# A change to a kernel

A Trainium2 kernel in Tile. Each change is traced through the code before it is run; then its result is given, and at the end why.

## The inputs

From the reference program:

~~~python
kernel_name = 'mk_adj_preln_d4_adj_64_1af81e'
~~~

The reference program's inputs, by name, type and shape:

~~~text
x: float32 [4096, 64]
adj: float32 [4096, 4096]
L0_gnn_r: float32 [1]
L0_gnn_w_att: float32 [128, 1]
L0_gnn_b_att: float32 [1]
L1_gnn_W: float32 [128, 64]
L1_gnn_b: float32 [64]
L2_gnn_W: float32 [2, 128, 64]
L3_gnn_weight: float32 [64, 64]
L3_gnn_bias: float32 [64]
~~~

## The kernel

This version passes the check below. Parts that the changes do not touch are left out, as marked.

~~~python
from contextlib import ExitStack
import concourse.bass as bass
import concourse.tile as tile
from concourse import mybir
from concourse._compat import with_exitstack
F32 = mybir.dt.float32
BF16 = mybir.dt.bfloat16
FP8 = mybir.dt.float8e4
I16 = mybir.dt.int16
I32 = mybir.dt.int32
U32 = mybir.dt.uint32
AF = mybir.ActivationFunctionType
ALU = mybir.AluOpType
AX = mybir.AxisListType
P = 128
N = 4096
D = 64
NCH = N // P
QW = 1024
NQ = N // QW
NB = QW // 512
QCH = QW // P
GC = 2
# ... lines 24 to 30 left out
NOISE2 = 2e-13
RSQRT_MIN = 1e-26
MAX_NEIGH = 100
# ... lines 34 to 45 stand in the diff
    nc = tc.nc
    V, S, G, T = nc.vector, nc.scalar, nc.gpsimd, nc.tensor
    keep = ctx.enter_context(tc.tile_pool(name="keep", bufs=1))
    adjp = ctx.enter_context(tc.tile_pool(name="adjp", bufs=3))
    psum = ctx.enter_context(tc.tile_pool(name="psum", bufs=1, space=bass.MemoryType.PSUM))
    def mm_bank(name):
        return psum.tile([P, 512], F32, tag="mm", bufs=4, name=name)
    def acc_banks(q, name):
        return [psum.tile([P, 512], F32, tag=f"acc{NB * (q % 2) + b}", name=f"{name}{q}_{b}") for b in range(NB)]
    def load_adj(q, g, name):
        t = adjp.tile([P, GC, QW], F32, tag="adj", name=f"{name}_adj{q}_{g}")
# ... lines 57 to 64 left out
    batt_t = keep.tile([P, 1], F32, name="batt_t")
# ... lines 66 to 80 left out
    diff = keep.tile([P, P], F32, name="diff")
    G.iota(diff, pattern=[[1, P]], base=0, channel_multiplier=-1, allow_small_or_imprecise_dtypes=True)
    ident = keep.tile([P, P], F32, name="ident")
    V.tensor_scalar(ident, diff, 0.0, None, op0=ALU.is_equal)
# ... lines 85 to 103 left out
    def layernorm_relu(pool, h, name):
        st = pool.tile([P, NCH], F32, tag="ln_st", name=f"{name}_st")
# ... lines 106 to 111 left out
        var = pool.tile([P, NCH], F32, tag="ln_v", name=f"{name}_v")
        sum_d(var, sq)
        V.tensor_scalar(var, var, 1.0 / D, LN_EPS, op0=ALU.mult, op1=ALU.add)
        _, inv = root(pool, var, NCH, name)
# ... lines 116 to 139 left out
    with tc.tile_pool(name="l0", bufs=1) as l0:
# ... lines 141 to 151 left out
        c_t, c2_t, m2c_t, kap_t = scalar("c_t"), scalar("c2_t"), scalar("m2c_t"), scalar("kap_t")
# ... lines 153 to 159 left out
        V.tensor_scalar(kap_t, c_t, MIN_NORM, T_SMALL2, op0=ALU.mult, op1=ALU.max)
        rc_t, irc_t = root(l0, c_t, 1, "rc")
        x2, beta, clipb, right = small("x2"), small("beta"), small("clipb"), small("right")
        floor = small("floor")
        with tc.tile_pool(name="l0s", bufs=1) as l0s:
# ... lines 165 to 180 left out
            la = l0s.tile([P, NCH], F32, name="la")
# ... lines 182 to 188 left out
            att = l0s.tile([P, NCH], F32, name="att")
            V.tensor_mul(att, la, lb)
            V.tensor_scalar_mul(att, att, 0.5)
            left = l0s.tile([P, NCH], F32, name="left")
# ... lines 193 to 266 left out
        def finish(q, acc):
            vt = l0w.tile([D + 1, QW], F32, tag="vt", bufs=1, name=f"vt{q}")
            for b in range(NB):
                S.copy(vt[:, b * 512 : (b + 1) * 512], acc[b][: D + 1, :])
            for m in range(QCH // 4):
                pt = mm_bank(f"vut{q}_{m}").rearrange("p (k d) -> p k d", k=4)
                for k in range(4):
                    col = (4 * m + k) * P
                    T.transpose(pt[:, k, : D + 1], vt[:, col : col + P], ident[: D + 1, : D + 1])
                n = q * QCH + 4 * m
                S.copy(vu[:, n : n + 4, :], pt[:, :, : D + 1])
        steps = [(q, g) for q in range(NQ) for g in range(NG)]
        state, lefts, accs = {}, {}, {}
        with tc.tile_pool(name="l0w", bufs=2) as l0w:
# ... lines 281 to 284 left out
                        lefts[q] = l0w.tile([P, QW], F32, tag="left", name=f"left{q}")
# ... lines 286 to 301 left out
        with tc.tile_pool(name="l0e", bufs=1) as l0e:
# ... lines 303 to 305 left out
            sup = l0e.tile([P, NCH, D], F32, name="sup")
# ... lines 307 to 392 left out
        _, inr = root(lw, nr, QCH, f"nr{q}")
# ... lines 394 to 434 left out
    tri_f = keep.tile([P, P], F32, name="tri_f")
    tri = keep.tile([P, P], BF16, name="tri")
    fill_f = keep.tile([P, P], F32, name="fill_f")
    fill = keep.tile([P, P], BF16, name="fill")
# ... lines 439 to 442 left out
    for q in range(NQ):
        acc = acc_banks(q, "l3")
        cnt = [mm_bank(f"cnt{q}_{b}") for b in range(NB)]
# ... lines 446 to 490 left out
def neighbours(ctx, tc, x_in, x, sh, adj_t, adj8, a8, over):
    nc = tc.nc
    V, S, G, T = nc.vector, nc.scalar, nc.gpsimd, nc.tensor
    l0 = ctx.enter_context(tc.tile_pool(name="l0", bufs=1))
    l0w = ctx.enter_context(tc.tile_pool(name="l0w", bufs=2))
    l0e = ctx.enter_context(tc.tile_pool(name="l0e", bufs=1))
    strm = ctx.enter_context(tc.tile_pool(name="strm", bufs=3))
    dram = ctx.enter_context(tc.tile_pool(name="dram0", bufs=1, space=bass.MemoryType.DRAM))
    psum = ctx.enter_context(tc.tile_pool(name="psum0", bufs=1, space=bass.MemoryType.PSUM))
    def block(name):
        return l0w.tile([P, 8, D], F32, tag="block", bufs=4, name=name)
    def load(b, v):
        a = strm.tile([P, 4, 512], F32, tag="a", name=f"a0_{b}_{v}")
        nc.sync.dma_start(
            a, adj_t[v * 4 * P : (v + 1) * 4 * P, b * 512 : (b + 1) * 512].rearrange("(c p) i -> p c i", p=P)
        )
        return a
# ... lines 508 to 538 stand in the diff
    twoc_t, negc_t, two_t = scalar("twoc_t"), scalar("negc_t"), scalar("two_t")
    V.memset(two_t, 2.0)
    V.tensor_mul(c_t, sh.r_t, sh.r_t)
    V.reciprocal(c_t, c_t)
    V.tensor_mul(c2_t, c_t, c_t)
    V.tensor_scalar_mul(m2c_t, c_t, -2.0)
    V.tensor_scalar_mul(twoc_t, c_t, 2.0)
    V.tensor_scalar_mul(negc_t, c_t, -1.0)
    V.tensor_scalar(kap_t, c_t, MIN_NORM, T_SMALL2, op0=ALU.mult, op1=ALU.max)
    rc_t, irc_t = sh.root(l0, c_t, 1, "rc")
    def bc(a, n):
        return a[:, :, None].to_broadcast([P, a.shape[1], n])
    def inv_root(a, n, name):
        y = l0e.tile([P, n], F32, tag=f"ir_y{n}", name=f"{name}_y")
        e = l0e.tile([P, n], F32, tag=f"ir_e{n}", name=f"{name}_e")
# ... lines 554 to 561 left out
        V.scalar_tensor_tensor(y, e, 5.0, y, op0=ALU.add, op1=ALU.mult)
# ... lines 563 to 566 left out
    def drain(gen):
        try:
            while True:
                next(gen)
        except StopIteration as end:
            return end.value
# ... lines 573 to 579 stand in the diff
    none = l0.tile([1, TW], F32, name="none")
    V.memset(none, 0.0)
    nc.scalar.dma_start(rows_d[0:1, :], none)
    def row(name):
        return l0.tile([P, NCH], F32, name=name)
# ... lines 585 to 591 stand in the diff
            V.tensor_reduce(st[:, rows_of(m)], x[:, rows_of(m), :], AX.X, ALU.add)
            V.tensor_scalar_mul(st[:, rows_of(m)], st[:, rows_of(m)], 1.0 / D)
            cen, sq = l0w.tile([P, 8, D], F32, tag="cen", bufs=4, name=f"cen{m}"), block(f"sq{m}")
            V.tensor_sub(cen, x[:, rows_of(m), :], bc(st[:, rows_of(m)], D))
            S.activation(sq, cen, AF.Square)
            V.tensor_reduce(var[:, rows_of(m)], sq, AX.X, ALU.add)
            cens.append(cen)
        V.tensor_scalar(var, var, 1.0 / D, LN_EPS, op0=ALU.mult, op1=ALU.add)
        _, inv = sh.root(l0, var, NCH, "ln0")
        for m in range(NQ):
            beside()
            V.tensor_mul(cens[m], cens[m], bc(inv[:, rows_of(m)], D))
            S.activation(h[:, rows_of(m), :], cens[m], AF.Relu)
            sq, sr = block(f"sqx{m}"), block(f"sqr{m}")
# ... lines 606 to 613 stand in the diff
        V.tensor_mul(tcl, pn, iv)
        V.tensor_scalar(tcl, tcl, rc_t, T_MAX, op0=ALU.mult, op1=ALU.min)
        V.tensor_scalar_add(y1, tcl, 1.0)
        S.activation(la, y1, AF.Ln)
        S.activation(lb, y1, AF.Ln, scale=-1.0, bias=two_t)
        V.tensor_scalar(iv, iv, irc_t, 0.5, op0=ALU.mult, op1=ALU.mult)
        V.scalar_tensor_tensor(tcl, y1, -1.0, tcl, op0=ALU.add, op1=ALU.subtract)
        V.tensor_copy(tab[:, :, D + 1], x2)
# ... lines 622 to 652 stand in the diff
            if b < EARLY:
                S.copy(a8[b][:, 4 * at : 4 * at + 4, :], a, saturate=False)
            else:
# ... lines 656 to 711 stand in the diff
            yield 0.4
            V.scalar_tensor_tensor(cand[:, :, lev, :], wi, NCH * 2.0**-23, wf, op0=ALU.mult, op1=ALU.add)
# ... lines 714 to 792 stand in the diff
            return l0e.tile([P, nk, ns], F32, tag=f"{tag}{nk}_{ns}", name=f"{tag}{name}")
        xj, right, floor = e_g[:, :, :, D + 1], e_g[:, :, :, D + 2], e_g[:, :, :, D + 3]
        den, gap, pr, y, e, w = (tile_(t) for t in ("den", "gap", "pr", "y", "e", "w"))
        V.tensor_scalar(gap, se, m2c_t, None, op0=ALU.mult)
        V.tensor_mul(den, xj, x2i)
        yield 0.4
        V.scalar_tensor_tensor(den, den, c2_t, gap, op0=ALU.mult, op1=ALU.add)
        V.tensor_add(pr, xj, x2i)
        yield 0.4
        V.tensor_scalar(den, den, 1.0, MIN_NORM, op0=ALU.add, op1=ALU.max)
        V.scalar_tensor_tensor(pr, pr, c_t, gap, op0=ALU.mult, op1=ALU.add)
        yield 0.4
        V.tensor_add(w, right, lf)
        S.activation(w, w, AF.Sigmoid)
        V.scalar_tensor_tensor(gap, den, kap_t, pr, op0=ALU.mult, op1=ALU.max)
# ... lines 808 to 818 left out
        V.scalar_tensor_tensor(y, e, 5.0, y, op0=ALU.add, op1=ALU.mult)
        yield 0.2
        V.scalar_tensor_tensor(gap, y, 0.375, gap, op0=ALU.mult, op1=ALU.mult)
# ... lines 822 to 827 left out
        S.activation(e, den, AF.Ln, scale=-1.0, bias=two_t)
        yield 0.2
        V.scalar_tensor_tensor(den, den, -1.0, gap, op0=ALU.add, op1=ALU.subtract)
        V.tensor_sub(pr, pr, e)
        yield 0.4
        V.scalar_tensor_tensor(pr, den, -2.0, pr, op0=ALU.mult, op1=ALU.add)
# ... lines 834 to 894 stand in the diff
        def fblock(name):
# ... lines 896 to 916 stand in the diff
        V.tensor_sub(sup, sup, t)
        yield 1.4
        t = fblock("s")
        S.activation(t, sup, AF.Square)
        t2 = fblock("h")
        V.tensor_mul(t2, sup, hh)
# ... lines 923 to 927 left out
        iun = yield from inv_root(a, nk, f"un{g}_{k0}")
        V.tensor_mul(a, a, iun)
        V.reciprocal(den, cb)
        V.scalar_tensor_tensor(a, a, rc_t, den, op0=ALU.mult, op1=ALU.mult)
        S.activation(f, a, AF.Tanh)
        yield 0.5
        V.scalar_tensor_tensor(f, f, irc_t, iun, op0=ALU.mult, op1=ALU.mult)
# ... lines 935 to 939 left out
        V.tensor_scalar(a, xy, twoc_t, 1.0, op0=ALU.mult, op1=ALU.add)
# ... lines 941 to 943 left out
        V.scalar_tensor_tensor(den, den, c2_t, a, op0=ALU.mult, op1=ALU.add)
        V.scalar_tensor_tensor(a, y2, c_t, a, op0=ALU.mult, op1=ALU.add)
# ... lines 946 to 969 left out
        ien = yield from inv_root(y2, nk, f"en{g}_{k0}")
# ... lines 971 to 977 left out
        V.tensor_mul(t, hh, bc(a, D))
        V.tensor_mul(sup, sup, bc(f, D))
        yield 1.4
# ... lines 981 to 1055 stand in the diff
    V, S, G, T = nc.vector, nc.scalar, nc.gpsimd, nc.tensor
    ident, diff, b1_t, b3_t, wab, w3_t, root = sh.ident, sh.diff, sh.b1_t, sh.b3_t, sh.wab, sh.w3_t, sh.root
    def over_d(a, n=NCH):
        return a[:, :, None].to_broadcast([P, n, D])
    def along_d(w, n=NCH):
        return w[:, None, :].to_broadcast([P, n, D])
    def sum_d(out_, a):
        V.tensor_reduce(out_, a, AX.X, ALU.add)
    GR = 8
    res = ctx.enter_context(tc.tile_pool(name="res", bufs=1))
    lw = ctx.enter_context(tc.tile_pool(name="lw", bufs=2))
    psum = ctx.enter_context(tc.tile_pool(name="psum2", bufs=1, space=bass.MemoryType.PSUM))
    for b in range(EARLY, NR):
        a8.append(res.tile([P, NCH, 512], FP8, name=f"a8_{b}"))
        nc.sync.dma_start(a8[b].bitcast(BF16), adj8[b])
    base = res.tile([P, NCH, D], F32, name="base")
    idb = res.tile([P, P], BF16, name="idb")
    V.tensor_copy(idb, ident)
    y3s = [res.tile([P, NCH, 3 * D + 2], BF16, name=f"y3_{s}") for s in "ab"]
    def bank(tag, name, bufs=2):
        return psum.tile([P, 512], F32, tag=tag, bufs=bufs, name=name)
# ... lines 1077 to 1082 left out
    def weigh(m, h, y3, w, name, bias=None):
# ... lines 1084 to 1094 left out
        else:
            pus = [bank("u", f"{name}_u{m}_{s}").rearrange("p (k e) -> p k e", k=4) for s in range(2)]
            for k in range(GR):
                half = slice(k % 2 * D, k % 2 * D + D)
# ... lines 1099 to 1117 left out
    def product(y3, cols, name, made, tail, order, done, beside, itself=False):
        first = [c for m in made[:-1] for c in range(m * GR, m * GR + GR)]
        last = range(made[-1] * GR, made[-1] * GR + GR)
        for at, m in enumerate(order):
            agg = lw.tile([P, GR, D], F32, tag="agg", bufs=3, name=f"{name}_agg{m}")
            accs = {}
            def part(k, chunks):
# ... lines 1125 to 1128 left out
                for c in chunks:
                    T.matmul(
                        acc, a8[n // 4][:, c, n % 4 * P : (n % 4 + 1) * P], y3[:, c, :cols],
                        start=(c == first[0] and k % 2 == 0), stop=(c == last[-1] and not itself),
                        skip_group_check=True,
                    )
            def end(k):
                if itself:
                    n = m * GR + k
                    T.matmul(
                        accs[k // 2][:, k % 2, :cols], idb, y3[:, n, :cols], start=False, stop=True,
                        skip_group_check=True,
# ... lines 1141 to 1143 left out
            if at == 0:
                for k in range(GR):
                    part(k, first)
                tail()
                for k in range(GR):
                    part(k, last)
                    end(k)
                continue
            for k in range(GR):
                part(k, first)
                part(k, last)
                end(k)
                if k == 5:
                    beside(order[at - 1])
# ... lines 1158 to 1163 stand in the diff
            weigh(m, ln_group(m, "ln1"), y3s[0], both(0), "l1", bias=b1_t)
        dgs = {}
        def l1_done(m, k2, acc, agg):
# ... lines 1167 to 1177 left out
            V.tensor_add(z, z, base[:, rows, :])
# ... lines 1179 to 1184 left out
            _, inr = root(lw, nr, GR, f"nr{m}")
# ... lines 1186 to 1195 left out
        def hop(m, k2, acc, agg):
            pair = agg[:, 2 * k2 : 2 * k2 + 2, :]
            joined(acc, pair)
            V.tensor_add(pair, pair, base[:, m * GR + 2 * k2 : m * GR + 2 * k2 + 2, :])
# ... lines 1200 to 1205 left out
        product(
            y3s[1], 3 * D, "l2a", up, lambda: weigh(NQ - 1, hs[NQ - 1], y3s[1], both(1), "l2"), up, hop, second_y
# ... lines 1208 to 1211 left out
                hs[m] = ln_group(m, "ln3")
                V.tensor_add(x[:, group(m), :], x[:, group(m), :], along_d(b3_t, GR))
        def third_y(m):
# ... lines 1215 to 1230 stand in the diff
                T.matmul(
                    accs[k // 2][:, k % 2, : 3 * D], wts[k // 4][:, (k % 4) * P : (k % 4 + 1) * P].bitcast(BF16),
                    y3[:, c, : 3 * D], start=(c == NCH - 1 and k % 2 == 0), stop=(c == 0), skip_group_check=True,
                )
        for q in range(NQ):
            accs = [bank("acc", f"l3_acc{q}_{k}", bufs=4).rearrange("p (k e) -> p k e", k=2) for k in range(4)]
            cnt = [bank("t" if b else "u", f"cnt{q}_{b}") for b in range(2)]
            pend = None
            for c in reversed(range(NCH)):
                head_, last = c == NCH - 1, c == 0
                masks = [a8[2 * q + b][:, c, :] for b in range(2)]
                for b in range(2):
                    T.matmul(cnt[b], tri, masks[b], start=head_, stop=last, skip_group_check=True)
                wts = [lw.tile([P, 512], I16, tag=f"wt{b}", bufs=3, name=f"wt{q}_{c}_{b}") for b in range(2)]
                if pend is not None:
# ... lines 1246 to 1262 left out
class Shared:
    def __init__(self, ctx, tc, x_in, r_in, w_att, b_att, w1, b1, w2, w3, b3):
        nc = tc.nc
        self.nc = nc
        keep = ctx.enter_context(tc.tile_pool(name="keep", bufs=1))
# ... lines 1268 to 1270 left out
        self.batt_t = keep.tile([P, 1], F32, name="batt_t")
        nc.scalar.dma_start(self.batt_t, b_att[None, :].to_broadcast([P, 1]))
        self.wl_t = keep.tile([P, D], F32, name="wl_t")
# ... lines 1274 to 1279 left out
        for half in (slice(0, D), slice(D, P)):
# ... lines 1281 to 1288 left out
        self.diff = keep.tile([P, P], F32, name="diff")
# ... lines 1290 to 1292 left out
        self.ident = keep.tile([P, P], F32, name="ident")
        nc.vector.tensor_scalar(self.ident, self.diff, 0.0, None, op0=ALU.is_equal)
    def root(self, pool, a, n, name):
        V, S = self.nc.vector, self.nc.scalar
# ... lines 1297 to 1306 left out
    def ln_group(self, pool, xx, h, name, block=None):
        V, S = self.nc.vector, self.nc.scalar
        st = pool.tile([P, 8], F32, tag="ln_st", name=f"{name}_st")
        if block is None:
            def block(k):
                return pool.tile([P, 8, D], F32, tag="ln_b", name=k)
# ... lines 1313 to 1317 left out
        var = pool.tile([P, 8], F32, tag="ln_v", name=f"{name}_v")
        V.tensor_reduce(var, sq, AX.X, ALU.add)
        V.tensor_scalar(var, var, 1.0 / D, LN_EPS, op0=ALU.mult, op1=ALU.add)
        _, inv = self.root(pool, var, 8, name)
# ... lines 1322 to 1324 left out
def tile_gnn_stack(ctx: ExitStack, tc: tile.TileContext, x_in, adj_t, r_in, w_att, b_att, w1, b1, w2, w3, b3, out):
    nc = tc.nc
    flag = ctx.enter_context(tc.tile_pool(name="flag", bufs=1))
    over = flag.tile([P, 1], F32, name="over")
    over_i = flag.tile([1, 1], I32, name="over_i")
    with ExitStack() as quick:
# ... lines 1331 to 1334 left out
        sh = Shared(quick, tc, x_in, r_in, w_att, b_att, w1, b1, w2, w3, b3)
        with ExitStack() as first:
            neighbours(first, tc, x_in, sh.x, sh, adj_t, adj8, a8, over)
        with tc.tile_pool(name="psumf", bufs=1, space=bass.MemoryType.PSUM) as pf:
# ... lines 1339 to 1349 left out
def kernel(x, adj, L0_gnn_r, L0_gnn_w_att, L0_gnn_b_att, L1_gnn_W, L1_gnn_b, L2_gnn_W, L3_gnn_weight, L3_gnn_bias):
# ... lines 1351 to 1367 left out
    for name, a in given.items():
        a = np.ascontiguousarray(a)
        arrays[f"in_{name}"] = a
        args.append(nc.dram_tensor(f"in_{name}", a.shape, mybir.dt.from_np(a.dtype), kind="ExternalInput").ap())
# ... lines 1372 to 1376 left out
~~~

## The check

Each version is built for the chip and then run in the instruction-level simulator with its race detector on. The run must end, and the outputs must be finite and agree with the reference within bounds. A version can fail by a data race, a semaphore race, a deadlock, NaN or inf, wrong values, a read of memory that it has not written, or a refusal by the build. The simulator fills memory that was never written with NaN and refuses most reads of bytes that still belong to an earlier tile. Tile gives a tile its slot at its first write; tiles of one tag take their slots in the order in which the code first writes them, while other ready work may be reordered; a deadlock over slots is found when the kernel is built.

## Change 1, to the kernel above

~~~diff
--- before.py
+++ after.py
@@ -34,12 +34,11 @@
 UNIT = 2.0**7
 UNIT_F = 2.0**23
 NW = N // 16
-NS = 7
-GRP = 8
-SUP = 16
-NO = 12
+NS = 4
+LB = 4
+NO = 4
 DQ = D + 1
-TW = D + 4
+TW = D + 5
 NR = N // 512
 EARLY = 3
 def general(ctx, tc, x_in, adj_t, r_in, w_att, b_att, w1, b1, w2, w3, b3, out):
@@ -508,31 +507,40 @@
     nc.sync.dma_start(x, x_in)
     pidx = l0.tile([P, 1], I32, name="pidx")
     G.iota(pidx, pattern=[[0, 1]], base=0, channel_multiplier=1)
-    p32_f = l0.tile([P, 1], F32, name="p32_f")
-    G.iota(p32_f, pattern=[[0, 1]], base=0, channel_multiplier=NCH, allow_small_or_imprecise_dtypes=True)
-    io16 = l0.tile([P, SUP], F32, name="io16")
-    G.iota(io16, pattern=[[1, SUP]], base=1, channel_multiplier=0, allow_small_or_imprecise_dtypes=True)
-    word_b = l0.tile([1, NCH, 8], BF16, name="word_b")
-    G.iota(word_b, pattern=[[1, NCH], [NCH, 8]], base=0, channel_multiplier=0, allow_small_or_imprecise_dtypes=True)
-    ones1 = l0.tile([1, P], BF16, name="ones1")
-    V.memset(ones1, 1.0)
-    noff = l0.tile([P, SUP, 16], F32, name="noff")
+    io = l0.tile([P, 512], F32, name="io")
+    G.iota(io, pattern=[[1, 512]], base=1, channel_multiplier=0, allow_small_or_imprecise_dtypes=True)
+    noff = l0.tile([P, LB, 16], F32, name="noff")
     G.iota(
-        noff, pattern=[[2 * N, SUP], [0, 16]], base=1 - 127 * NCH, channel_multiplier=0,
+        noff, pattern=[[2 * N, LB], [0, 16]], base=1 - 127 * NCH, channel_multiplier=0,
         allow_small_or_imprecise_dtypes=True,
     )
     pr_i = l0.tile([P, 1], I32, name="pr_i")
     pc_i = l0.tile([P, 1], I32, name="pc_i")
     pc_f = l0.tile([P, 1], F32, name="pc_f")
+    p_f = l0.tile([P, 1], F32, name="p_f")
     cc = l0.tile([P, 8], F32, name="cc")
-    wpack = l0.tile([P, 8], BF16, name="wpack")
+    wpack = l0.tile([P, 16, P + 8], BF16, name="wpack")
+    V.memset(wpack, 0.0)
+    V.tensor_copy(p_f, pidx)
     V.tensor_scalar(pr_i, pidx, 15, None, op0=ALU.bitwise_and)
     V.tensor_scalar(pc_i, pidx, 4, None, op0=ALU.logical_shift_right)
     V.tensor_scalar_add(pc_f, pc_i, 1.0)
-    V.tensor_scalar(cc, io16[:, :8], pc_f, None, op0=ALU.is_equal)
+    V.tensor_scalar(cc, io[:, :8], pc_f, None, op0=ALU.is_equal)
     V.tensor_scalar(pr_i, pr_i, 127 + 8, None, op0=ALU.add)
     V.tensor_scalar(pr_i, pr_i, 23, None, op0=ALU.logical_shift_left)
-    V.tensor_scalar_mul(wpack, cc, pr_i.bitcast(F32))
+    V.tensor_scalar(wpack[:, :, :8], cc[:, None, :].to_broadcast([P, 16, 8]), pr_i.bitcast(F32), None, op0=ALU.mult)
+    wflat = wpack.rearrange("p j w -> p (j w)")
+    num = l0.tile([P, 2], F32, name="num")
+    V.tensor_scalar(pr_i, pidx, 7, 5, op0=ALU.bitwise_and, op1=ALU.logical_shift_left)
+    V.tensor_scalar(pc_i, pidx, 3, None, op0=ALU.logical_shift_right)
+    V.tensor_add(num[:, 0:1], pr_i, pc_i)
+    V.tensor_scalar_add(num[:, 1:2], num[:, 0:1], 16.0)
+    io4 = l0.tile([P, NO], F32, name="io4")
+    G.iota(io4, pattern=[[1, NO]], base=0, channel_multiplier=0, allow_small_or_imprecise_dtypes=True)
+    io128 = l0.tile([P, P], F32, name="io128")
+    V.tensor_scalar_add(io128, io[:, :P], -1.0)
+    before = l0.tile([P, P], BF16, name="before")
+    V.tensor_scalar(before, sh.diff, 0.0, None, op0=ALU.is_gt)
     def scalar(name):
         return l0.tile([P, 1], F32, name=name)
     c_t, c2_t, m2c_t, kap_t = scalar("c_t"), scalar("c2_t"), scalar("m2c_t"), scalar("kap_t")
@@ -573,7 +581,6 @@
     tab = l0.tile([P, NCH, TW], F32, name="tab")
     h = tab[:, :, :D]
     x2 = l0.tile([P, NCH], F32, name="x2")
-    left = l0.tile([P, NCH], F32, name="left")
     beta = l0.tile([P, NCH], F32, name="beta")
     clipb = l0.tile([P, NCH], F32, name="clipb")
     rows_d = dram.tile([N + 1, TW], F32, name="rows_d")
@@ -585,7 +592,7 @@
     def rows_of(m):
         return slice(8 * m, 8 * m + 8)
     def row_stage(beside):
-        st, var, right = row("st"), row("var"), row("right")
+        st, var, right, left = row("st"), row("var"), row("right"), row("left")
         cens = []
         for m in range(NQ):
             beside()
@@ -606,8 +613,8 @@
             S.activation(sq, h[:, rows_of(m), :], AF.Square)
             G.tensor_mul(sr, h[:, rows_of(m), :], sh.wr_t[:, None, :].to_broadcast([P, 8, D]))
             V.tensor_reduce(x2[:, rows_of(m)], sq, AX.X, ALU.add)
+            G.tensor_mul(cens[m], h[:, rows_of(m), :], sh.wl_t[:, None, :].to_broadcast([P, 8, D]))
             V.tensor_reduce(right[:, rows_of(m)], sr, AX.X, ALU.add)
-            G.tensor_mul(cens[m], h[:, rows_of(m), :], sh.wl_t[:, None, :].to_broadcast([P, 8, D]))
         pn, tcl, y1, la, lb = row("pn"), row("tcl"), row("y1"), row("la"), row("lb")
         V.tensor_scalar_max(pn, x2, MIN_NORM)
         iv = drain(inv_root(pn, NCH, "att"))
@@ -622,31 +629,24 @@
         V.tensor_scalar(tab[:, :, D], x2, c_t, 1.0, op0=ALU.mult, op1=ALU.add)
         V.tensor_scalar_mul(pn, x2, c_t)
         V.tensor_scalar(tab[:, :, D + 3], pn, NOISE2, RSQRT_MIN, op0=ALU.mult, op1=ALU.add)
+        for m in range(NQ):
+            V.tensor_reduce(left[:, rows_of(m)], cens[m], AX.X, ALU.add)
         V.tensor_sub(la, la, lb)
         V.scalar_tensor_tensor(la, tcl, -2.0, la, op0=ALU.mult, op1=ALU.add)
         V.tensor_mul(la, la, iv)
         V.tensor_mul(tab[:, :, D + 2], right, la)
+        V.tensor_mul(left, left, la)
+        V.tensor_scalar_add(tab[:, :, D + 4], left, sh.batt_t)
         nc.scalar.dma_start(rows_d[1:, :].rearrange("(p n) w -> p n w", p=P), tab)
-        return la, cens
-    def row_rest(att, cens):
-        for m in range(NQ):
-            V.tensor_reduce(left[:, rows_of(m)], cens[m], AX.X, ALU.add)
-        V.tensor_mul(left, left, att)
-        V.tensor_scalar_add(left, left, sh.batt_t)
+    def row_rest():
         V.tensor_scalar(beta, x2, negc_t, 1.0, op0=ALU.mult, op1=ALU.add)
         V.tensor_scalar_max(clipb, beta, MIN_NORM)
     keys = {}
     def pack(u):
         b, part = divmod(u, 2)
         if part == 0:
-            keys[b] = l0w.tile([P, 4, NW], F32, tag="keys", bufs=3, name=f"keys{b}")
-        pk = psum.tile([P, 4, 16, 8], F32, tag="k", bufs=2, name=f"pk{u}")
-        chunks = slice(part * 16, part * 16 + 16)
-        T.matmul(
-            pk.rearrange("p k j w -> p k (j w)"), ones1,
-            word_b[:, None, chunks, :].rearrange("p k j w -> p k (j w)").to_broadcast([1, 4, 128]),
-            start=True, stop=False, skip_group_check=True,
-        )
+            keys[b] = [psum.tile([P, 2, NW], F32, tag="k", bufs=2, name=f"keys{b}_{s}") for s in range(2)]
+        pk = psum.tile([P, 512], F32, tag="pk", bufs=2, name=f"pk{u}")
         for v in range(4):
             at = part * 4 + v
             a = load(b, at)
@@ -656,56 +656,53 @@
                 f8 = strm.tile([P, 4, 512], FP8, tag="f8", name=f"f8_{b}_{at}")
                 S.copy(f8, a, saturate=False)
                 nc.scalar.dma_start(adj8[b][:, 4 * at : 4 * at + 4, :], f8.bitcast(BF16))
-            bits = a.bitcast(BF16).rearrange("p j (k i b) -> p j k i b", k=4, b=2)
+            bits = a.bitcast(BF16).rearrange("p j (i b) -> p j i b", b=2)
             for j in range(4):
-                for k in range(4):
-                    T.matmul(
-                        pk[:, k, 4 * v + j, :], bits[:, j, k, :, 1], wpack,
-                        start=False, stop=(v == 3 and j == 3), skip_group_check=True,
-                    )
+                w = 4 * v + j
+                T.matmul(
+                    pk, wflat[:, w * P : (w + 1) * P], bits[:, j, :, 1], start=(w == 0), stop=(w == 15),
+                )
             if v < 3:
                 yield
-        S.copy(keys[b][:, :, part * 128 : part * 128 + 128], pk.rearrange("p k j w -> p k (j w)"))
+        kt = l0w.tile([P, 512], F32, tag="kt", name=f"kt{u}")
+        S.activation(kt, pk, AF.Identity, bias=num[:, part : part + 1])
+        for k in range(LB):
+            T.transpose(
+                keys[b][k // 2][:, k % 2, part * P : part * P + P], kt[:, k * P : (k + 1) * P], sh.ident
+            )
         yield
-    LB = 4
     flags = l0.tile([P, NR, 4], F32, name="flags")
     V.memset(flags, 0.0)
     idx = [l0.tile([P, LB, NS], U32, name=f"idx{b}") for b in range(NR)]
-    ovx = [l0.tile([P, NO], U32, name=f"ovx{v}") for v in range(2)]
-    own = [l0.tile([P, NO], U32, name=f"own{v}") for v in range(2)]
-    mks = [l0.tile([P, NO], F32, name=f"mk{v}") for v in range(2)]
-    rems = {}
+    ovx = [l0.tile([P, NO], U32, name=f"ovx{b}") for b in range(NR)]
+    own = [l0.tile([P, NO], U32, name=f"own{b}") for b in range(NR)]
+    spots = {}
     def lists(nb):
-        sup, k0 = divmod(nb * LB, SUP)
-        nl = LB
         def tile_(tag, shape, dt=F32):
             return l0e.tile([P] + shape, dt, tag=tag, name=f"{tag}_{nb}")
-        if k0 == 0:
-            rems[sup] = l0w.tile([P, SUP, 48], F32, tag="rem", name=f"rem{sup}")
-        rem = rems[sup]
-        k16 = tile_("k16", [nl, 16])
+        k16 = tile_("k16", [LB, 16])
         scr = tile_("scr", [NW])
-        for k in range(nl):
-            kk = keys[nb][:, k, :]
+        for k in range(LB):
+            kk = keys[nb][k // 2][:, k % 2, :]
             V.max(k16[:, k, :8], kk)
             V.match_replace(scr, k16[:, k, :8], kk, 0.0)
             V.max(k16[:, k, 8:], scr)
-            yield 1.25
+            yield 1.35
         V.tensor_reduce(flags[:, nb, 0:1], k16[:, :, 15], AX.X, ALU.max)
         V.tensor_scalar(flags[:, nb, 0:1], flags[:, nb, 0:1], 256.0, None, op0=ALU.is_ge)
         yield 0.3
-        ki, wi = tile_("ki", [nl, 16], I32), tile_("wi", [nl, 16], I32)
-        wf, vf = tile_("wf", [nl, 16]), tile_("vf", [nl, 16])
+        ki, wi = tile_("ki", [LB, 16], I32), tile_("wi", [LB, 16], I32)
+        wf, vf = tile_("wf", [LB, 16]), tile_("vf", [LB, 16])
         V.tensor_copy(ki, k16)
         V.tensor_scalar(wi, ki, NW - NCH, 4, op0=ALU.bitwise_and, op1=ALU.logical_shift_left)
-        V.tensor_add(wf, wi, noff[:, k0 : k0 + nl, :])
+        V.tensor_add(wf, wi, noff)
         yield 0.6
         V.tensor_scalar(wi, ki, NCH - 1, None, op0=ALU.bitwise_and)
         V.tensor_add(wf, wf, wi)
         V.tensor_scalar(wi, ki, 8, None, op0=ALU.logical_shift_right)
         V.tensor_copy(vf, wi)
         yield 0.8
-        cand = tile_("cand", [nl, 3, 16])
+        cand = tile_("cand", [LB, 3, 16])
         for lev in range(3):
             V.tensor_scalar(wi, vf.bitcast(I32), 0x7F800000, None, op0=ALU.bitwise_and)
             V.tensor_sub(vf, vf, wi.bitcast(F32))
@@ -714,79 +711,135 @@
             V.scalar_tensor_tensor(cand[:, :, lev, :], wi, 0.0, cand[:, :, lev, :], op0=ALU.is_gt, op1=ALU.mult)
             yield 0.5
         V.tensor_reduce(flags[:, nb, 1:2], vf, AX.XY, ALU.max)
-        j8 = tile_("j8", [nl, 8])
-        for k in range(nl):
+        j8 = tile_("j8", [LB, 8])
+        for k in range(LB):
             V.max(j8[:, k, :], cand[:, k].rearrange("p l w -> p (l w)"))
             if k % 2:
                 yield 0.4
-        ji = tile_("ji", [nl, NS], I32)
+        ji = tile_("ji", [LB, NS], I32)
         V.tensor_copy(ji, j8[:, :, :NS])
         V.tensor_scalar(ji, ji, 2 * N - 1, None, op0=ALU.bitwise_and)
         V.tensor_scalar_min(idx[nb], ji, N)
         yield 0.6
-        cr, rm = cand.rearrange("p k l w -> p k (l w)"), rem[:, k0 : k0 + nl, :]
-        V.tensor_tensor(rm, cr, j8[:, :, NS - 1 : NS].to_broadcast([P, nl, 48]), op=ALU.is_lt)
-        V.tensor_mul(rm, rm, cr)
-        yield 0.9
-        if k0 + nl < SUP:
-            return
-        ov = l0e.tile([P, 16], F32, tag="ov", name=f"ov{sup}")
-        ovm, of = (l0e.tile([P, NO], F32, tag=t, name=f"{t}{sup}") for t in ("ovm", "of"))
-        oi, oj = (l0e.tile([P, NO], I32, tag=t, name=f"{t}{sup}") for t in ("oi", "oj"))
+        gather_slots(nb)
+        rem = tile_("rem", [LB, 48])
+        cr = cand.rearrange("p k l w -> p k (l w)")
+        V.tensor_tensor(rem, cr, j8[:, :, NS - 1 : NS].to_broadcast([P, LB, 48]), op=ALU.is_lt)
+        V.tensor_mul(rem, rem, cr)
+        yield 0.8
+        ov, om = tile_("ov", [16]), tile_("om", [16])
         rf = rem.rearrange("p k w -> p (k w)")
         V.max(ov[:, :8], rf)
-        yield 1.0
         V.match_replace(rf, ov[:, :8], rf, 0.0)
-        yield 1.0
         V.max(ov[:, 8:], rf)
-        V.tensor_copy(flags[:, nb, 2:3], ov[:, NO : NO + 1])
+        yield 1.1
+        cnt, cnb, at0 = tile_("cnt", [1]), tile_("cnb", [1], BF16), tile_("at0", [1])
+        V.tensor_copy(flags[:, nb, 2:3], ov[:, 15:16])
+        V.tensor_scalar(om, ov, 0.0, None, op0=ALU.is_gt)
+        V.tensor_reduce(cnt, om, AX.X, ALU.add)
+        V.tensor_copy(cnb, cnt)
+        pb = psum.tile([P, 512], F32, tag="s", bufs=2, name=f"pb{nb}")
+        T.matmul(pb[:, :1], before, cnb, start=True, stop=True)
+        vi, lo = tile_("vi", [16], I32), tile_("lo", [16], I32)
+        V.tensor_copy(vi, ov)
+        V.tensor_scalar(lo, vi, 255, None, op0=ALU.bitwise_and)
+        V.tensor_scalar(vi, vi, 8, None, op0=ALU.logical_shift_right)
+        V.tensor_scalar_mul(om, om, p_f)
         yield 1.2
-        V.tensor_copy(oi, ov[:, :NO])
-        V.tensor_scalar(ovm, ov[:, :NO], 0.0, None, op0=ALU.is_gt)
-        V.tensor_scalar(oj, oi, 2 * N - 1, None, op0=ALU.bitwise_and)
-        yield 0.5
-        V.tensor_scalar_min(ovx[sup], oj, N)
-        V.tensor_scalar(oj, oi, 13, None, op0=ALU.logical_shift_right)
-        V.scalar_tensor_tensor(mks[sup], oj, 1.0, ovm, op0=ALU.add, op1=ALU.mult)
-        yield 0.5
-        V.tensor_scalar(of, mks[sup], p32_f, float(SUP * sup), op0=ALU.add, op1=ALU.add)
-        V.tensor_mul(of, of, ovm)
-        V.tensor_scalar_min(own[sup], of, float(N))
-        yield 0.5
-    es, s_e, es_o, hi_o, s_o, on_o, w_o = {}, {}, {}, {}, {}, {}, {}
+        V.tensor_copy(at0, pb[:, :1])
+        pi, ci = tile_("pi", [16], I32), tile_("ci", [16], I32)
+        pf, cf = tile_("pf", [16]), tile_("cf", [16])
+        V.tensor_scalar(pi, io128[:, :16], at0, None, op0=ALU.add)
+        V.tensor_scalar(ci, pi, 7, None, op0=ALU.logical_shift_right)
+        V.tensor_copy(cf, ci)
+        V.tensor_scalar(pi, pi, P - 1, None, op0=ALU.bitwise_and)
+        V.tensor_copy(pf, pi)
+        V.scalar_tensor_tensor(flags[:, nb, 3:4], cnt, float(1 - NO * P), at0, op0=ALU.add, op1=ALU.add)
+        V.tensor_scalar(flags[:, nb, 3:4], flags[:, nb, 3:4], 1.0, 0.0, op0=ALU.subtract, op1=ALU.max)
+        yield 1.2
+        there = tile_("there", [16, P], BF16)
+        V.tensor_tensor(there, io128[:, None, :].to_broadcast([P, 16, P]), bc(pf, P), op=ALU.is_equal)
+        yield 2.3
+        inc = tile_("inc", [16, NO])
+        what = tile_("what", [16, NO, 3], BF16)
+        V.tensor_tensor(inc, io4[:, None, :].to_broadcast([P, 16, NO]), bc(cf, NO), op=ALU.is_equal)
+        for e, part in enumerate((vi, lo, om)):
+            V.tensor_mul(what[:, :, :, e], inc, bc(part, NO))
+        pc = psum.tile([P, 512], F32, tag="s", bufs=2, name=f"pc{nb}")
+        for s in range(16):
+            T.matmul(
+                pc[:, : NO * 3], there[:, s, :], what[:, s, :, :].rearrange("p c e -> p (c e)"),
+                start=(s == 0), stop=(s == 15),
+            )
+        yield 0.9
+        pe = pc[:, : NO * 3].rearrange("p (c e) -> p c e", e=3)
+        got, ei, ti = tile_("got", [NO, 3]), tile_("ei", [NO], I32), tile_("ti", [NO], I32)
+        ef, rw = tile_("ef", [NO]), tile_("rw", [NO])
+        V.tensor_copy(got, pe)
+        V.scalar_tensor_tensor(ei, got[:, :, 0], 256.0, got[:, :, 1], op0=ALU.mult, op1=ALU.add)
+        V.tensor_scalar(ti, ei, 2 * N - 1, None, op0=ALU.bitwise_and)
+        V.tensor_scalar_min(ovx[nb], ti, N)
+        yield 0.7
+        V.tensor_scalar(ti, ei, 13, None, op0=ALU.logical_shift_right)
+        V.tensor_scalar(ef, ei, 0, None, op0=ALU.is_gt)
+        V.scalar_tensor_tensor(rw, got[:, :, 2], float(NCH), ti, op0=ALU.mult, op1=ALU.add)
+        V.scalar_tensor_tensor(rw, rw, float(1 + LB * nb), ef, op0=ALU.add, op1=ALU.mult)
+        V.tensor_scalar_min(own[nb], rw, float(N))
+        yield 0.9
+        gather_packed(nb)
+        V.scalar_tensor_tensor(rw, ti, float(P), got[:, :, 2], op0=ALU.mult, op1=ALU.add)
+        V.scalar_tensor_tensor(rw, rw, 1.0, ef, op0=ALU.add, op1=ALU.mult)
+        spot = l0w.tile([P, NO, 512], F32, tag="spot", name=f"spot{nb}")
+        spots[nb] = spot
+        yield 0.4
+        for c in range(NO):
+            V.tensor_scalar(spot[:, c, :], io, rw[:, c : c + 1], None, op0=ALU.is_equal)
+            yield 0.4
+    NE = LB * NS + NO
+    es, hi, s_e, x2e, lfe = {}, {}, {}, {}, {}
     def fetch(dst, at):
         G.indirect_dma_start(
             out=dst, out_offset=None, in_=rows_d, in_offset=bass.IndirectOffsetOnAxis(ap=at, axis=0)
         )
-    def gather(item):
-        kind, n = item
-        if kind == "tile":
-            g, k = divmod(n, GRP)
-            if k == 0:
-                es[g] = l0w.tile([P, GRP, NS, TW], F32, tag="es", name=f"es{g}")
+    def gather_slots(nb):
+        g, q = divmod(nb, 2)
+        if q == 0:
+            es[g] = l0w.tile([P, 2, NE, TW], F32, tag="es", name=f"es{g}")
+            hi[g] = l0w.tile([P, 2, NO, TW], F32, tag="hi", name=f"hi{g}")
+        for k in range(LB):
             for s in range(NS):
-                fetch(es[g][:, k, s, :], idx[n // LB][:, n % LB, s : s + 1])
-            return
-        es_o[n] = l0e.tile([P, NO, TW], F32, tag="es_o", name=f"es_o{n}")
-        hi_o[n] = l0e.tile([P, NO, TW], F32, tag="hi_o", name=f"hi_o{n}")
-        for s in range(NO):
-            fetch(es_o[n][:, s, :], ovx[n][:, s : s + 1])
-        for s in range(NO):
-            fetch(hi_o[n][:, s, :], own[n][:, s : s + 1])
-    def chunk(item):
-        kind, n = item
-        if kind == "tile":
-            g, k = divmod(n, GRP)
-            if k == 0:
-                s_e[g] = l0w.tile([P, GRP, NS], F32, tag="s_e", name=f"s_e{g}")
-            pd = block(f"pd{n}")[:, :NS, :]
-            V.tensor_mul(pd, es[g][:, k, :, :D], h[:, n, None, :].to_broadcast([P, NS, D]))
-            V.tensor_reduce(s_e[g][:, k, :], pd, AX.X, ALU.add)
-            return
-        s_o[n] = l0e.tile([P, 1, NO], F32, tag="s_o", name=f"s_o{n}")
-        pd = l0e.tile([P, NO, D], F32, tag="pd_o", name=f"pd_o{n}")
-        V.tensor_mul(pd, es_o[n][:, :, :D], hi_o[n][:, :, :D])
-        V.tensor_reduce(s_o[n][:, 0, :], pd, AX.X, ALU.add)
+                fetch(es[g][:, q, k * NS + s, :], idx[nb][:, k, s : s + 1])
+    def gather_packed(nb):
+        g, q = divmod(nb, 2)
+        for c in range(NO):
+            fetch(es[g][:, q, LB * NS + c, :], ovx[nb][:, c : c + 1])
+        for c in range(NO):
+            fetch(hi[g][:, q, c, :], own[nb][:, c : c + 1])
+    def chunk(nb):
+        g, q = divmod(nb, 2)
+        tiles = slice(LB * nb, LB * nb + LB)
+        if q == 0:
+            s_e[g] = l0w.tile([P, 2, NE], F32, tag="s_e", name=f"s_e{g}")
+            x2e[g] = l0w.tile([P, 2, NE], F32, tag="x2e", name=f"x2e{g}")
+            lfe[g] = l0w.tile([P, 2, NE], F32, tag="lfe", name=f"lfe{g}")
+        ns = LB * NS
+        pd = l0e.tile([P, NE, D], F32, tag="pd", name=f"pd{nb}")
+        e, own_ = es[g][:, q], hi[g][:, q]
+        V.tensor_mul(
+            pd[:, :ns, :].rearrange("p (k s) d -> p k s d", k=LB),
+            e[:, :ns, :D].rearrange("p (k s) d -> p k s d", k=LB),
+            h[:, tiles, None, :].to_broadcast([P, LB, NS, D]),
+        )
+        for dst, col in ((x2e, D + 1), (lfe, D + 4)):
+            S.copy(
+                dst[g][:, q, :ns].rearrange("p (k s) -> p k s", k=LB),
+                tab[:, tiles, col : col + 1].to_broadcast([P, LB, NS]),
+            )
+            S.copy(dst[g][:, q, ns:], own_[:, :, col])
+        yield 1.2
+        V.tensor_mul(pd[:, ns:, :], e[:, ns:, :D], own_[:, :, :D])
+        V.tensor_reduce(s_e[g][:, q, :], pd, AX.X, ALU.add)
+        yield 1.9
     def weights(se, e_g, x2i, lf, name):
         nk, ns = se.shape[1:]
         def tile_(tag):
@@ -834,61 +887,39 @@
         V.tensor_mul(w, w, pr)
         yield 0.4
         return w
-    def overflow(v):
-        tiles = slice(v * SUP, v * SUP + SUP)
-        on = l0e.tile([P, NO, SUP], F32, tag="on", name=f"on{v}")
-        lo = l0e.tile([P, NO, SUP], F32, tag="lo", name=f"lo{v}")
-        lf = l0e.tile([P, NO], F32, tag="lf", name=f"lf{v}")
-        V.tensor_tensor(on, bc(mks[v], SUP), io16[:, None, :].to_broadcast([P, NO, SUP]), op=ALU.is_equal)
-        V.tensor_mul(lo, on, left[:, None, tiles].to_broadcast([P, NO, SUP]))
-        V.tensor_reduce(lf, lo, AX.X, ALU.add)
-        yield 1.0
-        w = yield from weights(s_o[v], es_o[v][:, None, :, :], hi_o[v][:, None, :, D + 1], lf[:, None, :], f"o{v}")
-        V.tensor_mul(on, on, bc(w[:, 0, :], SUP))
-        w_o[v] = on
-        yield 0.3
-    banks = {}
-    def sums(g, k0, k1):
-        tiles = slice(g * GRP + k0, g * GRP + k1)
-        nk = k1 - k0
+    vs = {}
+    def sums(g, q0, q1):
+        part = slice(q0, q1)
         w = yield from weights(
-            s_e[g][:, k0:k1, :], es[g][:, k0:k1, :, :], bc(x2[:, tiles], NS), bc(left[:, tiles], NS), f"{g}_{k0}"
+            s_e[g][:, part, :], es[g][:, part, :, :], x2e[g][:, part, :], lfe[g][:, part, :], f"{g}_{q0}"
         )
-        if k0 == 0:
-            banks[g] = psum.tile([P, 2, 512], F32, tag="v", bufs=2, name=f"v{g}")
-        for q in range(k0 // 4, k1 // 4):
-            pv = banks[g][:, q, : 4 * DQ].rearrange("p (k e) -> p k e", k=4)
-            for k in range(4 * q, 4 * q + 4):
-                ek = es[g][:, k, :, :DQ]
-                V.tensor_mul(ek, ek, bc(w[:, k - k0, :], DQ))
-                yield 0.7
+        if q0 == 0:
+            vs[g] = l0w.tile([P, 8, DQ], F32, tag="vs", name=f"vs{g}")
+        for q in range(q0, q1):
+            nb = 2 * g + q
+            ek = es[g][:, q, :, :DQ]
+            V.tensor_mul(ek, ek, bc(w[:, q - q0, :], DQ))
+            yield 1.5
+            bank = psum.tile([P, 512], F32, tag="v", bufs=2, name=f"v{nb}")
+            pv = bank[:, : LB * DQ]
+            slots = es[g][:, q, : LB * NS, :DQ].rearrange("p (k s) e -> p s k e", k=LB)
             for s in range(NS):
                 T.matmul(
-                    pv, sh.ident, es[g][:, 4 * q : 4 * q + 4, s, :DQ], start=(s == 0), stop=False,
+                    pv.rearrange("p (k e) -> p k e", k=LB), sh.ident, slots[:, s], start=(s == 0), stop=False,
                     skip_group_check=True,
                 )
-    def more_sums(v, t0, t1):
-        nt = t1 - t0
-        for s in range(NO):
-            vo = l0w.tile([P, GRP, DQ], F32, tag="vo", bufs=3, name=f"vo{v}_{t0}_{s}")[:, :nt, :]
-            eo = es_o[v][:, s, :DQ]
-            if s % 3 == 2:
-                for k in range(nt):
-                    S.activation(vo[:, k, :], eo, AF.Copy, scale=w_o[v][:, s, t0 + k : t0 + k + 1])
-            else:
-                V.tensor_mul(vo, eo[:, None, :].to_broadcast([P, nt, DQ]), bc(w_o[v][:, s, t0:t1], DQ))
-            for q in range(nt // 4):
-                g, half = divmod((v * SUP + t0) // 4 + q, 2)
-                T.matmul(
-                    banks[g][:, half, : 4 * DQ], sh.ident, vo[:, 4 * q : 4 * q + 4, :].rearrange("p k e -> p (k e)"),
-                    start=False, stop=(s == NO - 1), skip_group_check=True,
-                )
-            yield 0.5
+            for c in range(NO):
+                for k in range(LB):
+                    T.matmul(
+                        pv[:, k * DQ : (k + 1) * DQ], spots[nb][:, c, k * P : (k + 1) * P],
+                        es[g][:, q, LB * NS + c, :DQ], start=False, stop=(c == NO - 1 and k == LB - 1),
+                        skip_group_check=True,
+                    )
+            S.copy(vs[g][:, q * LB : q * LB + LB, :], pv.rearrange("p (k e) -> p k e", k=LB))
     def finish(g, k0, k1):
         nk = k1 - k0
-        nq = nk // 4
         rows = slice(g * 8 + k0, g * 8 + k1)
-        pv = banks[g][:, k0 // 4 : k1 // 4, : 4 * DQ].rearrange("p h (k e) -> p h k e", k=4)
+        pv = vs[g][:, k0:k1, :]
         hh, xi, cb = h[:, rows, :], x2[:, rows], clipb[:, rows]
         def t1(name):
             return l0e.tile([P, nk], F32, tag=f"f_{name}{nk}", name=f"f_{name}{g}_{k0}")
@@ -896,21 +927,16 @@
             return block(f"f_{name}{g}_{k0}")[:, :nk, :]
         def sum_d(o, a):
             V.tensor_reduce(o, a, AX.X, ALU.add)
-        def by4(a):
-            return a.rearrange("p (h k) d -> p h k d", h=nq)
         t, sup = fblock("t"), l0e.tile([P, 8, D], F32, tag="f_sup", name=f"f_sup{g}_{k0}")[:, :nk, :]
         a, fac, u2, den, f, y2, xy, hs = (t1(k) for k in ("a", "fac", "u2", "den", "f", "y2", "xy", "hs"))
-        V.tensor_mul(by4(t), by4(hh), pv[:, :, :, :D])
+        V.tensor_mul(t, hh, pv[:, :, :D])
         V.tensor_scalar_mul(fac, cb, 3.0 / 16.0)
         V.tensor_mul(f, fac, beta[:, rows])
         yield 1.0
         sum_d(a, t)
-        V.tensor_mul(by4(sup), pv[:, :, :, :D], by4(bc(f, D)))
+        V.tensor_mul(sup, pv[:, :, :D], bc(f, D))
         yield 1.4
-        V.scalar_tensor_tensor(
-            a.rearrange("p (h k) -> p h k", h=nq), a.rearrange("p (h k) -> p h k", h=nq), m2c_t, pv[:, :, :, D],
-            op0=ALU.mult, op1=ALU.add,
-        )
+        V.scalar_tensor_tensor(a, a, m2c_t, pv[:, :, D], op0=ALU.mult, op1=ALU.add)
         V.tensor_mul(a, a, fac)
         yield 0.3
         V.tensor_mul(t, hh, bc(a, D))
@@ -981,75 +1007,60 @@
         V.tensor_add(sup, sup, t)
         V.tensor_add(x[:, rows, :], x[:, rows, :], sup)
         yield 1.4
+    PACE_MB, PACE_DMA, LANDED, SLOW = 3.6, 1.27, 8.0, 1.1
     engines = {mybir.EngineType.PE, mybir.EngineType.DVE, mybir.EngineType.Activation, mybir.EngineType.Pool}
     with tc.manual_schedule(engines=engines):
-        units = [pack(u) for u in range(16)]
-        done_u = [0]
-        def pack_some(n):
-            while n and done_u[0] < 16:
-                try:
-                    next(units[done_u[0]])
-                    n -= 1
-                except StopIteration:
-                    done_u[0] += 1
-        att, cens = row_stage(lambda: pack_some(1))
-        current = []
+        units = [pack(u) for u in range(2 * NR)]
+        packed = [0]
+        def pack_one():
+            next(units[packed[0] // 4])
+            packed[0] += 1
+        row_stage(pack_one)
+        now, pool_at = 44.0, 52.0
+        arrived = [38.0 + PACE_MB * (m - 8) for m in range(8 * NR)]
+        listed, begun, chunks = 0, [], 0
+        landed, side = [], []
         todo = [lists(nb) for nb in range(NR)]
-        drain(todo.pop(0))
-        items = [("tile", n) for n in range(NCH)]
-        items.insert(28, ("over", 1))
-        items.insert(12, ("over", 0))
-        gather(items[0])
-        gather(items[1])
-        row_rest(att, cens)
-        pack_some(8)
-        side = []
-        def portion(cost):
-            turn = 0
-            while cost > 0 and (side or current):
-                pool = side if side and (turn % 2 == 0 or not current) else current
-                turn += 1
-                try:
-                    cost -= next(pool[0])
-                except StopIteration:
-                    pool.pop(0)
-        def ready(nb):
-            while len(todo) > NR - 1 - nb:
-                current.append(todo.pop(0))
-            while current:
-                drain(current.pop(0))
-        def settle():
-            while side:
-                drain(side.pop(0))
-        units_at = [2, 2, 2, 1, 1] * 2 + [3, 3, 2] + [2] * 4 + [2, 2, 2, 1, 1] * 2
-        begin = {0: 1, 5: 2, 10: 3, 13: 4, 17: 5, 22: 6, 27: 7}
-        after = {
-            7: [lambda: sums(0, 0, 8)],
-            12: [lambda: overflow(0), lambda: more_sums(0, 0, 8), lambda: finish(0, 0, 8)],
-            16: [lambda: sums(1, 0, 8), lambda: more_sums(0, 8, 16), lambda: finish(1, 0, 8)],
-            24: [lambda: sums(2, 0, 8)],
-            28: [lambda: sums(3, 0, 4)],
-            29: [
-                lambda: overflow(1), lambda: more_sums(1, 0, 8), lambda: finish(2, 0, 8),
-                lambda: more_sums(1, 8, 12), lambda: finish(3, 0, 4),
-            ],
-            33: [lambda: sums(3, 4, 8), lambda: more_sums(1, 12, 16), lambda: finish(3, 4, 8)],
+        ends = []
+        row_rest_done = False
+        follow = {
+            1: [sums(0, 0, 2), finish(0, 0, 8)],
+            3: [sums(1, 0, 2), finish(1, 0, 8)],
+            5: [sums(2, 0, 2), finish(2, 0, 8)],
+            6: [sums(3, 0, 1)],
+            7: [sums(3, 1, 2), finish(3, 0, 8)],
         }
-        for i, item in enumerate(items):
-            pack_some(units_at[i] if i < len(units_at) else 0)
-            if i in begin and begin[i] >= NR - len(todo):
-                current.append(todo.pop(0))
-            if i + 2 < len(items):
-                kind, n = items[i + 2]
-                ready(n // LB if kind == "tile" else n * 4 + 3)
-                if kind == "tile" and n in (16, 24):
-                    settle()
-                gather(items[i + 2])
-            chunk(item)
-            side.extend(make() for make in after.get(i, ()))
-            portion(7.5)
-        while side:
-            drain(side.pop(0))
+        pending = []
+        while listed < NR or pending or side:
+            while packed[0] < 8 * NR and arrived[packed[0]] <= now + 1.0:
+                pack_one()
+            job = None
+            if listed < NR and packed[0] >= 8 * (listed + 1):
+                job = todo[listed]
+            elif pending and pending[0][1] <= now:
+                job = pending[0][2]
+            elif side:
+                job = side[0]
+            if job is None:
+                times = [t for _, t, _ in pending[:1]]
+                if packed[0] < 8 * NR:
+                    times.append(arrived[packed[0]])
+                now = max(now + 0.1, min(times))
+                continue
+            try:
+                now += SLOW * next(job)
+            except StopIteration:
+                if side and job is side[0]:
+                    side.pop(0)
+                elif pending and job is pending[0][2]:
+                    nb = pending.pop(0)[0]
+                    side.extend(follow.get(nb, []))
+                else:
+                    if listed == 0:
+                        row_rest()
+                    pool_at = max(pool_at, now) + PACE_DMA * (LB * NS + 2 * NO)
+                    pending.append((listed, pool_at + LANDED, chunk(listed)))
+                    listed += 1
         V.tensor_reduce(over, flags.rearrange("p b f -> p (b f)"), AX.X, ALU.add)
 def layers123(ctx, tc, x, sh, adj8, a8, out):
     nc = tc.nc
@@ -1158,6 +1169,16 @@
     with tc.manual_schedule(
         engines={mybir.EngineType.PE, mybir.EngineType.DVE, mybir.EngineType.Activation, mybir.EngineType.Pool}
     ):
+        tri_f = res.tile([P, P], F32, name="tri_f")
+        tri = res.tile([P, P], BF16, name="tri")
+        fill_f = res.tile([P, P], F32, name="fill_f")
+        fill = res.tile([P, P], BF16, name="fill")
+        low_t = res.tile([P, 1], F32, name="low_t")
+        V.memset(low_t, -(128.0 - MAX_NEIGH) * UNIT)
+        V.tensor_scalar(tri_f, diff, 0.0, -UNIT, op0=ALU.is_lt, op1=ALU.mult)
+        V.scalar_tensor_tensor(tri, ident, 128.0 * UNIT, tri_f, op0=ALU.mult, op1=ALU.add)
+        V.tensor_scalar(fill_f, diff, 0.0, -UNIT, op0=ALU.is_gt, op1=ALU.mult)
+        V.scalar_tensor_tensor(fill, ident, -129.0 * UNIT, fill_f, op0=ALU.mult, op1=ALU.add)
         hs = {}
         V.memset(y3s[0][:, :, 3 * D : 3 * D + 1], 1.0)
         for m in range(NQ - 1):
@@ -1215,16 +1236,6 @@
             weigh(m, hs[m], y3s[1], None, "l3")
         product(y3s[0], 3 * D, "l2b", up, lambda: second_y(NQ - 1), down, l2b_done, third_y)
         y3 = y3s[1]
-        tri_f = res.tile([P, P], F32, name="tri_f")
-        tri = res.tile([P, P], BF16, name="tri")
-        fill_f = res.tile([P, P], F32, name="fill_f")
-        fill = res.tile([P, P], BF16, name="fill")
-        low_t = res.tile([P, 1], F32, name="low_t")
-        V.memset(low_t, -(128.0 - MAX_NEIGH) * UNIT)
-        V.tensor_scalar(tri_f, diff, 0.0, -UNIT, op0=ALU.is_lt, op1=ALU.mult)
-        V.scalar_tensor_tensor(tri, ident, 128.0 * UNIT, tri_f, op0=ALU.mult, op1=ALU.add)
-        V.tensor_scalar(fill_f, diff, 0.0, -UNIT, op0=ALU.is_gt, op1=ALU.mult)
-        V.scalar_tensor_tensor(fill, ident, -129.0 * UNIT, fill_f, op0=ALU.mult, op1=ALU.add)
         def weighted(q, accs, item):
             c, wts = item
             for k in range(8):
~~~

### Trace

1. The hunks in order.
 - Constants: `NS` 7 to 4, `NO` 12 to 4, `TW` = 69, `LB` = 4; `GRP` and `SUP` go.
 - Setup: `io`, padded `wpack` [P,16,136], `num`, `io4`, `io128`, `before`; `word_b`, `ones1` go.
 - `row_stage`: `left` is made there and stored in column D+4 of `tab`.
 - `pack`: keys become two PSUM tiles of tag "k" (bufs 2); `pk` (bufs 2); SBUF `kt`; transposes.
 - `lists`: per-block leftovers are packed by matmul into tag "s" (bufs 2); `spot` [P,4,512] F32 in `l0w`; gathers are issued inside.
 - `gather_slots`, `gather_packed`, `chunk`, `sums`, `finish`: `es`, `hi`, `s_e`, `x2e`, `lfe`, `vs`, PSUM tag "v".
 - The driver loop: a simulated clock picks the emission order.
 - `layers123`: the `tri` and `fill` constants are built earlier.

2. PSUM room. "k": [P,2,256] F32 is 2048 bytes, one bank, 2 slots. "pk", "s" and "v" take 2 slots of one bank each. The sum is 8, which is what the Trainium skill's PSUM page gives per partition. It fits.

3. The padded weights. `wflat[:, w*P:(w+1)*P]` starts at 128w, and the nonzero words of row j start at 136j. For j = w they land at columns 8w..8w+7: w=0 gives 0..7, w=7 gives 56..63, w=15 gives 120..127. Row j = w-1 ends at 8w-128, at most -8 for w ≤ 15, so outside; row w+1 begins at 8w+136, outside too. `V.memset(wpack, 0.0)` covers the pad. Output row m = 8w+c gets `num` = (m&7)*32 + (m>>3), with 16 added for part 1: a distinct word number below 256. Sixteen matmuls run with start at w=0 and stop at w=15 in one bank that nothing else shares. Sound.

4. bf16 operands. `vi = ov >> 8`: ov stays below 4*8192 = 32768, so vi ≤ 127; `lo` ≤ 255; `om*p_f` ≤ 127; counts ≤ 16. All are exact in bf16. `got[:,:,0]*256 + got[:,:,1]` rebuilds the number in fp32.

5. Rows gathered. `left` is reduced from `cens` before `tab[:, :, D + 4]` is written, and `tab` goes to `rows_d` after all five extra columns. Row 0 is `none`, which is [1, TW]. `chunk` copies columns D+1 and D+4, both written. Closed.

6. Can `keys` stall? The loop's start has `now` = 44 and `packed` = 8 (two loops of four `beside()`). Arrivals are 38 + 3.6(m-8). Index 11, which carries the transposes into keys1, arrives at 48.8, so it is emitted once now ≥ 47.8. Each key trip costs 1.1*1.35 = 1.485, so after three trips now = 48.455, and `V.max` for k=3 is not yet emitted. The transposes into `keys1_1` come before that last reader of `keys0_1`. PE waits for DVE, but the k=3 reads need only the finished keys0 and nothing later on PE. No cycle; `pb0` simply queues behind. Block 2's transposes (index 19, arriving 77.6) come after block 1's key trips.

7. Length of one `lists`. Yields: 4*1.35 = 5.4; 0.3; 0.6; 0.8; three levels at 0.9 = 2.7; j8 0.8; 0.6; 0.8; 1.1; 1.2; 1.2; 2.3; 0.9; 0.7; 0.9; 0.4; 4*0.4 = 1.6. The sum is 22.3, times `SLOW` 1.1 about 24.5. A block of eight packs arrives every 28.8.

8. `spot`. It is made by `l0w.tile([P, NO, 512], F32, tag="spot", name=f"spot{nb}")` without its own `bufs`, and `l0w` has `bufs=2`. So spot0 and spot1 hold both slots, and the first write of spot2 needs spot0 released. The only reader of `spots[nb]` is `T.matmul(... spots[nb][:, c, k * P : (k + 1) * P], ...)` in `sums`. Question: is `sums(0, 0, 2)` emitted before `lists(2)` writes spot2?

9. The driver by hand.
 - `lists(0)` has 44 to 68.5. It appends (0, pool_at + 8) with pool_at = 68.5 + 1.27*24 = 99.0, due 107.
 - Index 15 arrives at 63.2, so packed ≥ 16 at 68.5 and `lists(1)` runs to 93. Now pool_at = 99.0 + 30.5 = 129.5, so chunk 1 is due near 137.5.
 - Index 23 arrives at 92, so packed ≥ 24 at 93. The first branch, `if listed < NR and packed[0] >= 8 * (listed + 1)`, picks `lists(2)` and keeps it to its end, near 117.5.
 - `follow[1]`, which holds `sums(0, 0, 2)`, enters `side` only when `pending` entry 1 has run out, at 137.5 at the earliest.

 Thus all of `lists(2)`, its four `V.tensor_scalar(spot[:, c, :], io, ...)` included, is emitted ahead of `sums(0)`.

10. Does that form a cycle? The spot2 write is a DVE instruction and waits for spot0's PE readers. Those matmuls follow `V.tensor_mul(ek, ek, ...)` and the `weights` operations of `sums(0)`, on DVE and later in the code; also `chunk(0)` and `chunk(1)`, again later DVE work. `tc.manual_schedule(engines=engines)` names DVE, so the code order is the DVE order by its name and by the pacing built around it. The old driver agrees: it called `settle()` before gathering tiles 16 and 24, so that the third `es` group followed the sums of the first. DVE therefore stands at spot2 waiting for work queued behind it. If DVE were reordered freely the sums could move up; that is the one doubt.

11. Can rounding of the clock save it? The margin between 117.5 and 137.5 is 20, and priority alone places `lists(2)` first. No schedule variation enters: the clock is plain Python at build time.

12. The same shape in other tags. `es`, `hi`, `s_e`, `x2e` and `lfe` have two slots for groups. `lists(4)` gathers es2 on Pool, where waiting for `sums(0)` holds Pool but not DVE by itself. The `spot` stop comes first anyway.

13. `layers123`: `tri` and `fill` in `res` are written once, before use; moving them earlier alters no reader.

14. Forecast: the packing arithmetic, banks and table columns hold. The fault met first is the third `spot` tile in a two-slot tag, whose release depends on DVE work emitted after it. The order is fixed at build, so a deadlock over slots is expected there.

Verdict before the run: it deadlocks (chance of passing: 10 in 100).

### Result

The version deadlocked.

~~~text
DeadlockException: Deadlock detected!
Tile spot2_1218 (needed by I-1219, InstTensorScalarPtr from kernel.py::796) is waiting for a slot of tag 'spot' of pool 'l0w' (bufs=2); all of that tag's slots are held by spot0_682, spot1_936.
Tile keys4_0_1266 (needed by I-1405, InstMatmult from kernel.py::670) is waiting for a slot of tag 'k' of pool 'psum0' (bufs=2); all of that tag's slots are held by keys3_0_962, keys3_1_963.
Tile a0_4_7_1542 (needed by I-1543, InstDMACopy from kernel.py::503) is waiting for a slot of tag 'a' of pool 'strm' (bufs=3); all of that tag's slots are held by a0_4_4_1437, a0_4_5_1471, a0_4_6_1524.
If the tiles on a line above must be live at the same time, raise bufs= for their tag or give some of them another tag.
  line 1384, in kernel: with tile.TileContext(nc) as tc:
~~~

## Trying a fix

Steps 8 to 10 found this fault: spot2_1218, for I-1219, finds the `bufs=2` slots held by spot0_682 and spot1_936. `keys4_0` behind `keys3_0` and `keys3_1`, and `a0_4_7` behind three loads, are followers. Step 12's `es` groups need the same cure.

~~~diff
--- before.py
+++ after.py
@@ -677,5 +677,6 @@
     ovx = [l0.tile([P, NO], U32, name=f"ovx{b}") for b in range(NR)]
     own = [l0.tile([P, NO], U32, name=f"own{b}") for b in range(NR)]
-    spots = {}
+    spot_of = [l0.tile([P, NO], F32, name=f"spot_of{b}") for b in range(NR)]
+    keyed, settled = [0], [0]
     def lists(nb):
         def tile_(tag, shape, dt=F32):
@@ -688,4 +689,6 @@
             V.match_replace(scr, k16[:, k, :8], kk, 0.0)
             V.max(k16[:, k, 8:], scr)
+            if k == LB - 1:
+                keyed[0] += 1
             yield 1.35
         V.tensor_reduce(flags[:, nb, 0:1], k16[:, :, 15], AX.X, ALU.max)
@@ -789,11 +792,6 @@
         gather_packed(nb)
         V.scalar_tensor_tensor(rw, ti, float(P), got[:, :, 2], op0=ALU.mult, op1=ALU.add)
-        V.scalar_tensor_tensor(rw, rw, 1.0, ef, op0=ALU.add, op1=ALU.mult)
-        spot = l0w.tile([P, NO, 512], F32, tag="spot", name=f"spot{nb}")
-        spots[nb] = spot
+        V.scalar_tensor_tensor(spot_of[nb], rw, 1.0, ef, op0=ALU.add, op1=ALU.mult)
         yield 0.4
-        for c in range(NO):
-            V.tensor_scalar(spot[:, c, :], io, rw[:, c : c + 1], None, op0=ALU.is_equal)
-            yield 0.4
     NE = LB * NS + NO
     es, hi, s_e, x2e, lfe = {}, {}, {}, {}, {}
@@ -901,4 +899,8 @@
             V.tensor_mul(ek, ek, bc(w[:, q - q0, :], DQ))
             yield 1.5
+            spot = l0w.tile([P, NO, 512], F32, tag="spot", name=f"spot{nb}")
+            for c in range(NO):
+                V.tensor_scalar(spot[:, c, :], io, spot_of[nb][:, c : c + 1], None, op0=ALU.is_equal)
+                yield 0.4
             bank = psum.tile([P, 512], F32, tag="v", bufs=2, name=f"v{nb}")
             pv = bank[:, : LB * DQ]
@@ -912,9 +914,11 @@
                 for k in range(LB):
                     T.matmul(
-                        pv[:, k * DQ : (k + 1) * DQ], spots[nb][:, c, k * P : (k + 1) * P],
+                        pv[:, k * DQ : (k + 1) * DQ], spot[:, c, k * P : (k + 1) * P],
                         es[g][:, q, LB * NS + c, :DQ], start=False, stop=(c == NO - 1 and k == LB - 1),
                         skip_group_check=True,
                     )
             S.copy(vs[g][:, q * LB : q * LB + LB, :], pv.rearrange("p (k e) -> p k e", k=LB))
+        if q1 == 2:
+            settled[0] += 1
     def finish(g, k0, k1):
         nk = k1 - k0
@@ -1033,8 +1037,8 @@
         pending = []
         while listed < NR or pending or side:
-            while packed[0] < 8 * NR and arrived[packed[0]] <= now + 1.0:
+            while packed[0] < min(8 * NR, 8 * keyed[0] + 11) and arrived[packed[0]] <= now + 1.0:
                 pack_one()
             job = None
-            if listed < NR and packed[0] >= 8 * (listed + 1):
+            if listed < NR and packed[0] >= 8 * (listed + 1) and listed // 2 < settled[0] + 2:
                 job = todo[listed]
             elif pending and pending[0][1] <= now:
~~~

Each `spot` is now built in `sums` beside its matmuls, so its slot waits only for earlier sums. `lists(4)` and `lists(6)` wait for the sums two groups back, which frees `es` and `s_e`. Because that gate lets the clock run on, `keyed` holds the next keys' transposes until the previous keys are read. Eight [P, 4] tiles are added; no large buffer is. Hidden value or race faults in the new packing remain the risk. Chance of passing: 80 in 100.

The patched version passed the check.

The run confirms that the patched version has no slot cycle left; it was not run on a chip. Moving `spot` into `sums` cures the fault for the check. The `settled` gate gives up running `lists(4)` and `lists(6)` ahead of sums two groups back, and `keyed` holds back some transposes of the next keys. Neither limit was tested alone, so neither is proven necessary.

## Why change 1 failed

The deciding rule comes from the message and the code: a tag with two slots takes a third tile only once one of the two held tiles is released. Here the readers of both held tiles need DVE work that stands behind the third tile's first write in the DVE order. Before the change no `spot` tile crossed from `lists` to `sums`: `overflow` built the selector `on` in the queue `side`, ahead of the `more_sums` that read it. `settle()` drained the pending sums before tiles 16 and 24 were gathered, which kept the two `es` slots in step.

On a chip. The build stops while the instructions are being ordered, so no program exists and nothing reaches a chip.

The trace in hindsight. Steps 8 to 10 decided it and hold. The result settles step 10's doubt about DVE reordering: the first write of spot2 held the queue. Step 6's close on `keys` also stands, since the keys4 line follows from the stopped queue. Step 12's concern about `es` and its fellows stays open: the message does not name them, and the patched version passes with a gate that no run tested alone.

To carry over. When a change makes a tile in an earlier pipeline stage than the one that reads it, under a fixed engine order, count how many are first written before the first one's last reader is emitted and compare that with `bufs`. A count above `bufs` is not yet a deadlock, as the `keys` tiles of step 6 show: it is one where every release that could free a slot needs work that stands behind the waiting write in its engine's order.
